# A change to a kernel

A Trainium2 kernel in Tile for eight cores. Each change is traced through the code before it is run; then its result is given, and at the end why.

## The inputs

From the reference program:

~~~python
kernel_name = 'mk_xattn_ffn_d2_seqx_r8_aa58ba'
~~~

The reference program's inputs, by name, type and shape, before any split over the cores:

~~~text
x: bfloat16 [16, 128, 256]
ctx_2048: bfloat16 [16, 128, 256]
mask_Bx1x2048_fk1: bfloat16 [16, 1, 256]
L0_xattn_ssm_kernel: bfloat16 [16, 256]
L0_xattn_D: bfloat16 [16]
L0_ffn_wa: bfloat16 [256, 16]
L0_ffn_rg: bfloat16 [16, 256, 128]
L0_ffn_rgb: bfloat16 [16, 128]
L0_ffn_rw1: bfloat16 [16, 256, 128]
L0_ffn_rb1: bfloat16 [16, 128]
L0_ffn_rw2: bfloat16 [16, 128, 256]
L0_ffn_rb2: bfloat16 [16, 256]
L0_ffn_sg: bfloat16 [2, 256, 128]
L0_ffn_sgb: bfloat16 [2, 128]
L0_ffn_sw1: bfloat16 [2, 256, 128]
L0_ffn_sb1: bfloat16 [2, 128]
L0_ffn_sw2: bfloat16 [2, 128, 256]
L0_ffn_sb2: bfloat16 [2, 256]
L1_xattn_Wq: bfloat16 [128, 128]
L1_xattn_bq: bfloat16 [128]
L1_xattn_Wk: bfloat16 [128, 128]
L1_xattn_bk: bfloat16 [128]
L1_xattn_Wv: bfloat16 [128, 128]
L1_xattn_bv: bfloat16 [128]
L1_ffn_W_fc: bfloat16 [1024, 256]
L1_ffn_W_proj: bfloat16 [256, 1024]
~~~

## The kernel

This version passes the check below. Parts that the changes do not touch are left out, as marked.

~~~python
import concourse.bass as bass
from concourse import mybir
BF = mybir.dt.bfloat16
F32 = mybir.dt.float32
FH = mybir.dt.float16
TSC = 1.0 / 32.0
EUL = 2.718281828459045
ALU = mybir.AluOpType
ACTF = mybir.ActivationFunctionType
AX = mybir.AxisListType
ALLG = [list(range(8))]
NEG = 1.0e6
BIG = 1.0e18
SCL = 8.0 ** -0.5
def input_shard_spec():
    B = ("core_a", "core_b", "hbm")
    return {
        "x": (B, None, None),
        "ctx_2048": (B, None, None),
        "mask_Bx1x2048_fk1": (B, None, None),
        "L1_ffn_W_fc": (B, None),
        "L1_ffn_W_proj": (None, B),
    }
def _ap(ap, dims, off=0):
    return bass.AP(ap.tensor, ap.offset + off, [list(ap.ap[0])] + [list(d) for d in dims])
GENOME = {}
class Bank:
    def __init__(self):
        self.users, self.tile, self.left, self.hold = [], None, 0, {}
    def f32(self, *shape):
        return self._v(self.tile, shape)
    def as_(self, dt, *shape):
        return self._v(self.tile.bitcast(dt), shape)
    def _v(self, ap, shape):
        n = 1
        for d in shape:
            n *= d
        ap = ap[:, 0:n]
        if len(shape) == 1:
            return ap
        names = [f"a{i}" for i in range(len(shape))]
        return ap.rearrange("p (" + " ".join(names) + ") -> p " + " ".join(names), **{n_: d for n_, d in zip(names, shape)})
class Op:
    __slots__ = ("eng", "dur", "fn", "deps", "succ", "alloc", "banks", "prio", "ready", "need", "idx", "lat", "bias", "start", "cls", "name", "mode",
                 "alts", "alt", "lat0")
class Plan:
    CROSS, SAME = 100.0, 127.0
    CAPS = {"x0": 3, "x1": 3, "S": 3, "E": 4, "F": 2}
    def __init__(self):
        self.ops, self.keys, self.bias, self.tag = [], {}, 0.0, {}
        self.all_banks = []
    def add(self, eng, dur, fn, r=(), w=(), a=(), alloc=(), after=(), lat=0.0, cls=None, mode="f", alts=()):
        o = Op()
        o.cls, o.mode, o.name = cls, mode, [k for k in tuple(w) + tuple(a) if isinstance(k, str)]
        o.alts, o.alt, o.alloc, o.idx, o.lat0, o.bias = ((eng, float(dur), fn),) + tuple(alts), 0, tuple(alloc), len(self.ops), lat, self.bias
        deps = set(after)
        for k in r:
            st = self.keys.setdefault(k, [[], [], []])
            deps.update(st[1])
            st[2].append(o)
        for k in a:
            st = self.keys.setdefault(k, [[], [], []])
            deps.update(st[0])
            deps.update(st[2])
            st[1].append(o)
        for k in w:
            st = self.keys.setdefault(k, [[], [], []])
            deps.update(st[1])
            deps.update(st[2])
            self.keys[k] = [[o], [o], []]
        deps.discard(o)
        o.deps, o.succ = sorted(deps, key=lambda d: d.idx), []
        for d in o.deps:
            d.succ.append(o)
        o.banks = tuple(dict.fromkeys(self.tag.get(k, k) for k in tuple(r) + tuple(w) + tuple(a) if isinstance(self.tag.get(k, k), Bank)))
        for b in o.banks:
            if not b.users:
                self.all_banks.append(b)
            b.users.append(o)
        self.ops.append(o)
        return o
    def order(self, nbanks, genome):
        for o in self.ops:
            o.alt = genome[o.idx][1] % len(o.alts) if genome else 0
            o.eng, o.dur, o.fn = o.alts[o.alt]
            o.need, o.ready, o.lat = len(o.deps), 0.0, o.lat0
        for b in self.all_banks:
            b.left, b.hold = len(b.users), {}
        for o in reversed(self.ops):
            o.prio = o.dur + o.lat + max([s_.prio + (self.SAME if s_.eng == o.eng else self.CROSS) for s_ in o.succ], default=0.0)
        for o in self.ops:
            o.prio = 1.0e6 - o.idx if o.eng == "D" else o.prio + o.bias + (genome[o.idx][0] if genome else 0.0)
        free = [(0.0, i) for i in range(nbanks)]
        clock, pend = {}, {}
        for e in "VSGTD":
            clock[e], pend[e] = 0.0, []
        for o in self.ops:
            if o.need == 0:
                pend[o.eng].append(o)
        res, flight, xfer = [], [], 0.0
        bar = next(o for o in self.ops if "scr" in o.name)
        blocked = True
        pmode = "f"
        held = {c: 0 for c in self.CAPS}
        self.occ = [[] for _ in range(nbanks + 1)]
        left = len(self.ops)
        choice = {}
        dirty = set("VSGTD")
        while left:
            best = None
            for e in "VSGTD":
                lst = pend[e]
                if not lst:
                    continue
                if e not in dirty and e != "T":
                    c = choice[e]
                    if c is not None and (best is None or c[0] < best[0]):
                        best = c
                    continue
                cand = []
                ck = clock[e]
                for o in lst:
                    if e == "D" and blocked and o.idx > bar.idx:
                        continue
                    t = ck if ck > o.ready else o.ready
                    for b in o.banks:
                        for e2, te in b.hold.items():
                            if e2 != e and te + self.CROSS > t:
                                t = te + self.CROSS
                    if o.alloc:
                        n = len(o.alloc)
                        if len(free) < n or (o.cls and held[o.cls] + n > self.CAPS[o.cls]):
                            continue
                        t = max(t, free[n - 1][0])
                    cand.append((t, o))
                choice[e] = None
                dirty.discard(e)
                if not cand:
                    continue
                t, o = min(cand, key=lambda c: (c[0], -c[1].prio, c[1].idx))
                while True:
                    near = [c for c in cand if c[1].prio > o.prio and c[0] <= t + 60.0 + (0.6 * o.dur if c[1].prio > o.prio + 2000.0 else 0.0)]
                    if not near:
                        break
                    t, o = max(near, key=lambda c: (c[1].prio, -c[1].idx))
                choice[e] = (t, o)
                if best is None or t < best[0]:
                    best = (t, o)
            assert best is not None, "no operation can run"
            t, o = best
            e = o.eng
            dirty.add(e)
            pend[e].remove(o)
            for b in o.alloc:
                x = free.pop(0)
                b.tile, b.t0, b.cls = x[1], t, o.cls
                if o.cls:
                    held[o.cls] += 1
            if e == "T":
                if o.mode != pmode:
                    o.dur += 109.0
                pmode = o.mode
            end = t + o.dur
            if e == "D":
                xfer = max(t + 1030.0, xfer) + o.dur
                end = t + 379.0
                o.lat = xfer + 1070.0 - end
                flight.append(xfer + 1070.0)
                if len(flight) >= 8:
                    end = max(end, flight[-8])
            clock[e] = end
            o.start = t
            if o is bar:
                blocked = False
            res.append(o)
            left -= 1
            for b in o.banks:
                b.hold[e] = end
                for u in b.users:
                    dirty.add(u.eng)
                b.left -= 1
                if b.left == 0:
                    tf = max([u.start + u.dur for u in b.users]) + self.CROSS
                    if b.tile <= nbanks:
                        free.append((tf, b.tile))
                        free.sort()
                        self.occ[b.tile].append((b.t0, tf))
                    if b.cls:
                        held[b.cls] -= 1
            for s_ in o.succ:
                s_.need -= 1
                s_.ready = max(s_.ready, o.start + 379.0 + o.lat + self.CROSS if e == "D" else 0.0, end + (0.0 if e == "D" else o.lat) + (self.SAME if s_.eng == e else self.CROSS))
                if s_.need == 0:
                    pend[s_.eng].append(s_)
                    dirty.add(s_.eng)
        res.sort(key=lambda o: (o.start, o.idx))
        return res
def kernel(tc, ins, outs):
    nc = tc.nc
    V, S, G, T = nc.vector, nc.scalar, nc.gpsimd, nc.tensor
    ins = {k: v[tuple([slice(None)] * len(v.shape))] for k, v in ins.items()}
    out = outs[0][:, :, :]
    from contextlib import ExitStack
    with ExitStack() as es:
        cp = es.enter_context(tc.tile_pool(name="cp", bufs=1))
        ps = es.enter_context(tc.tile_pool(name="ps", bufs=1, space=bass.MemoryType.PSUM))
        dr = es.enter_context(tc.tile_pool(name="dr", bufs=1, space=bass.MemoryType.DRAM))
        P = Plan()
        NB = 6
        def ct(shape, dt, name):
            return cp.tile(shape, dt, name=name)
        def dve(dur, fn, **k):
            return P.add("V", dur, fn, **k)
        def act(dur, fn, **k):
            return P.add("S", dur, fn, **k)
        def pool(dur, fn, **k):
            return P.add("G", dur, fn, **k)
        def pe(dur, fn, **k):
            return P.add("T", dur, fn, **k)
        def cpy(n, dst, src, half=False, eng="S", **k):
            o = [("S", 50.0 + 0.836 * n, lambda: S.copy(dst(), src())), ("V", (65.0 + 0.52 * n) if half else (65.0 + 1.045 * n), lambda: V.tensor_copy(dst(), src()))]
            if eng == "V":
                o.reverse()
            return P.add(*o[0], alts=o[1:], **k)
        def dma(nbytes, dst, src, w, r=()):
            return P.add("D", max(nbytes / 330.0, 70.0), lambda: nc.sync.dma_start(out=dst, in_=src), w=w, r=r, lat=2000.0)
        def dmas(dst, src, w, nb=8192):
            return dma(nb, dst, src, w)
# ... lines 229 to 232 left out
        scr = dr.tile([16, 384], BF, name="scr")
        cscr = dr.tile([16, 128], BF, name="cscr")
# ... lines 235 to 251 left out
        def load_chunk(kind, st, n):
            nm = f"{kind}{st}"
            g_t = ct([128, n, 2, 128], BF, "wg" + nm)
            u_t = ct([128, n, 2, 128], BF, "wu" + nm)
            d_t = ct([128, n, 256], BF, "wd" + nm)
            for t_, key in ((g_t, "g"), (u_t, "w1")):
                src = ins[f"L0_ffn_{kind}{key}"][st:st + n]
                dma(65536 * n, t_[:].rearrange("p e k f -> p e (k f)"), src.rearrange("e (p k) f -> p e (k f)", k=2), [key + nm])
            dma(65536 * n, d_t[:], ins[f"L0_ffn_{kind}w2"][st:st + n].rearrange("e f d -> f e d"), ["w2" + nm])
            for j in range(n):
                e = st + j + (2 if kind == "r" else 0)
                wmap[e] = (g_t, u_t, d_t, j, nm)
# ... lines 264 to 274 left out
        WA = ct([128, 2, 16], BF, "WA")
# ... lines 276 to 294 left out
        for i in range(8, 16, 4):
            load_chunk("r", i, 4)
        ident = ct([128, 128], BF, "ident")
        identh = ct([128, 128], FH, "identh")
        id32 = ct([128, 128], FH, "id32")
        ones = ct([128, 512], BF, "ones")
        nhalf = ct([128, 1], F32, "nhalf")
        eul = ct([128, 16], F32, "eul")
        sel = ct([128, 16, 128], BF, "sel")
        acc = ps.tile([128, 2, 256], F32, name="acc")
        avt = ps.tile([128, 2, 256], F32, name="avt")
        banks = [ps.tile([128, 512], F32, name=f"bank{i}")[:, :] for i in range(NB)]
# ... lines 307 to 311 left out
        P.bias = 60000.0
        pool(130, lambda: G.memset(ident[:], 0.0), w=["ident"])
        pool(300, lambda: G.affine_select(out=ident[:], in_=ident[:], compare_op=ALU.not_equal, fill=1.0, base=0,
                                          pattern=[[-1, 128]], channel_multiplier=1), w=["ident"])
        dve(102, lambda: V.tensor_copy(identh[:], ident[:]), r=["ident"], w=["identh"])
        dve(102, lambda: V.tensor_scalar(id32[:], ident[:], 1.0 / TSC, None, ALU.mult), r=["ident"], w=["id32"])
        dve(541, lambda: V.memset(ones[:], 1.0), w=["ones"])
        dve(20, lambda: V.memset(nhalf[:], -0.5), w=["nhalf"])
        P.bias = 0.0
# ... lines 321 to 323 left out
        dve(108, lambda: V.memset(e0[0:1, :], 1.0), w=["e0"])
        zt = ct([128, 128], BF, "zt")
        dve(50, lambda: V.memset(zt[:], 0.0), w=["zt"])
        epsl = ct([128, 2], F32, "epsl")
        dve(20, lambda: V.memset(epsl[:, 0:1], 1e-5), w=["epsl"])
# ... lines 329 to 355 left out
        def to_l(src, skeys, dst, dkey, lb, second):
            bk = Bank()
            def f():
                for b in range(2):
                    T.transpose(bk.as_(FH, 2, 128)[:, b, :], src[:, b, lb * 128:(lb + 1) * 128], identh[:])
            pe(220, f, r=list(skeys) + ["identh"], w=[bk], alloc=[bk])
            pv = lambda: bk.as_(FH, 32, 8)
            dv = dst[:, lb, :, :, :].rearrange("p b h i -> p (b h) i")
            cpy(256, lambda: dv[:, :, 0:8], pv, True, r=[bk], w=[dkey + "a"])
            cpy(256, lambda: dv[:, :, 8:16], pv, True, second, r=[bk], w=[dkey + "b"])
# ... lines 366 to 368 left out
                def f(mb=mb, b=b):
                    base = ce[:, mb, b, :, :]
                    in0 = _ap(base, [[16, 16], [0, 8], [1, 8]])
                    in1 = _ap(base, [[16, 16], [1, 8], [1, 8]])
                    V.tensor_tensor(kv[:, mb, :, b, :].rearrange("p h (d i) -> p h d i", d=8), in0, in1, ALU.mult)
# ... lines 374 to 379 left out
        P.bias = 0.0
        pe(263, lambda: T.matmul(acc[:].rearrange("p b l -> p (b l)"), lhsT=ident[:], rhs=xs[:].rearrange("p b l -> p (b l)"),
                                 start=True, stop=False, skip_group_check=True), r=["ident", "xs"], w=["acc0", "acc1"])
        ys = ct([128, 2, 16, 2, 64], FH, "ys")
        for hq in range(4):
            for lb in range(2):
                bk = Bank()
                def f(hq=hq, lb=lb, bk=bk):
                    yp = bk.f32(4, 2, 64)
                    for hh in range(4):
                        h = hq * 4 + hh
                        o = yp[:, hh, :, :]
                        if lb == 0:
                            T.matmul(o, lhsT=Tt[:, h, 0:128], rhs=kv[:, 0, h, :, :], start=True, stop=True)
                        else:
                            T.matmul(o, lhsT=Tt[:, h, 128:256], rhs=kv[:, 0, h, :, :], start=True, stop=False)
                            T.matmul(o, lhsT=Tt[:, h, 0:128], rhs=kv[:, 1, h, :, :], start=False, stop=True)
# ... lines 397 to 407 left out
                    def f(eng=V, b=b, lb=lb, hf=hf):
                        in0 = ys[:, lb, 8 * hf:8 * hf + 8, b, :].rearrange("p h (d j) -> p d h j", d=8)
                        in1 = _ap(qe[:, lb, b, 8 * hf:8 * hf + 8, :], [[1, 8], [16, 8], [1, 8]])
                        eng.tensor_tensor(P1[:, b, lb, :, 8 * hf:8 * hf + 8, :], in0, in1, ALU.mult)
                    dve(335, f, alts=[("G", 1230.0, lambda f=f: f(G))], r=[f"ys{lb}{2 * hf}", f"ys{lb}{2 * hf + 1}", f"qe{lb}a", f"qe{lb}b"], w=[f"P1{b}{lb}{hf}"])
                def f(b=b, lb=lb):
                    for d in range(8):
                        T.matmul(acc[:, b, lb * 128:(lb + 1) * 128], lhsT=P1[:, b, lb, d, :, :].rearrange("p h j -> p (h j)"),
                                 rhs=id32[:], start=False, stop=(lb == 1 and d == 7), skip_group_check=True)
# ... lines 417 to 420 left out
        def f(bkb=bkb):
            for q in range(9):
                T.transpose(bkb.as_(BF, 9, 4)[:, q, :], rows[:, q, :], ident[0:4, 0:4])
        pe(300, f, r=["rowsg0", "rowsg1", "rowsb10", "rowsb11", "ident"], w=[bkb], alloc=[bkb])
        dve(110, lambda bkb=bkb: V.tensor_copy(bc[:], bkb.as_(BF, 9, 4)), r=[bkb], w=["bc"])
        bk = Bank()
        pe(60, lambda bk=bk: T.transpose(bk.as_(BF, 4), mblk[:], ident[0:4, 0:4]), r=["mblk", "ident"], w=[bk], alloc=[bk])
        dve(80, lambda bk=bk: V.tensor_copy(colb[:], bk.as_(BF, 4)), r=[bk], w=["colb"])
        ind = ct([128, 2, 128], BF, "ind")
# ... lines 430 to 443 left out
        def moe_in(b):
# ... lines 445 to 447 left out
            def f():
                for k in range(2):
                    T.transpose(bk.as_(FH, 2, 128)[:, k, :], xn[:, b, :].rearrange("p (d k) -> p k d", k=2)[:, k, :], identh[:])
            pe(220, f, r=[k_("xn"), "identh"], w=[bk], alloc=[bk])
            cpy(256, lambda: xnT[:, b, :, :], lambda: bk.as_(FH, 2, 128), True, r=[bk], w=[k_("xnT")])
            def f():
                for k in range(2):
                    T.matmul(bl.f32(16), lhsT=xnT[:, b, k, :], rhs=WA[:, k, :], start=(k == 0), stop=(k == 1))
            pe(200, f, r=[k_("xnT"), "WA"], w=[bl], alloc=[bl])
            lg, sg = pr[:, b, 1, :], rp[:, b, 0:2]
            dve(81, lambda: V.tensor_copy(lg, bl.f32(16)), r=[bl], w=[k_("lg")])
            dve(85, lambda: V.max(m8[:, b, :], lg), r=[k_("lg")], w=[k_("m8")])
            dve(69, lambda: V.tensor_scalar(sg, m8[:, b, 0:2], -1.0, 85.0, ALU.mult, ALU.min), r=[k_("m8")], w=[k_("sg")])
            pool(664, lambda: G.tensor_tensor(sg, eul[:, 0:2], sg, ALU.pow), r=["eul"], w=[k_("sg")])
# ... lines 462 to 472 left out
            dve(146, lambda: V.scalar_tensor_tensor(cmb[:, b, 2:18], lg, dsum[:, b, 2:3], pr[:, b, 0, :], ALU.add, ALU.mult),
                r=[k_("lg"), k_("w2_"), k_("mk"), "cmbo"], w=[k_("cmb")])
            pe(70, lambda: T.transpose(bm.as_(BF, 128)[0:18, :], cmb[:, b, :], ident[:]), r=[k_("cmb"), "ident"], w=[bm], alloc=[bm])
            dve(131, lambda: V.tensor_copy(cT[0:18, b, :], bm.as_(BF, 128)[0:18, :]), r=[bm], w=[k_("cT")])
            P.bias -= 14000.0
# ... lines 478 to 483 left out
                def f(q=q, bq=bq):
                    for j in range(4):
                        T.matmul(bq.f32(4, 128)[:, j, :], lhsT=sel[:, q * 4 + j, :], rhs=cT[:, b, :], start=True, stop=True)
# ... lines 487 to 500 left out
            def f():
                if b:
                    T.matmul(bk.f32(2, 256)[:, 1, :], lhsT=urow[:, q, :], rhs=ind[:].rearrange("k i t -> k (i t)"), start=True, stop=False,
                             skip_group_check=True)
                for gu, t_ in ((1, u_t), (0, g_t)):
                    for i in range(2):
                        for k in range(2):
                            T.matmul(bk.f32(2, 2, 128)[:, gu, i, :], lhsT=t_[:, j + i, k, :], rhs=xnT[:, b, k, :],
                                     start=(k == 0 and not (b and gu)), stop=(k == 1), skip_group_check=(b == 1))
# ... lines 510 to 547 left out
        def attn_prep():
# ... lines 549 to 553 left out
            def f():
                for i in range(3):
                    T.transpose(bk.as_(BF, 3, 128)[:, i, :], wqkv[:, i, :], ident[:])
            pe(320, f, r=["wqkv0", "wqkv1", "wqkv2", "ident"], w=[bk], alloc=[bk])
            cpy(128, lambda: WvT[:], lambda: bk.as_(BF, 3, 128)[:, 2, :], True, r=[bk], w=["WvT"])
            for p in range(2):
# ... lines 560 to 578 left out
            def f():
                for v in range(4):
                    T.matmul(bv.f32(4)[:, v:v + 1], lhsT=rr(vrow, v), rhs=ones[0:1, 0:1], start=True, stop=True)
            pe(60, f, r=["vrow", "ones"], w=[bv], alloc=[bv])
            dve(70, lambda: V.tensor_copy(vsel[:], bv.f32(4)), r=[bv], w=["vsel"])
            for p in range(2):
                bK = Bank()
                def f(p=p, bK=bK):
                    kps = bK.f32(512)
                    T.matmul(kps, lhsT=rr(WkA, p), rhs=cs[:].rearrange("c b s -> c (b s)"), start=True, stop=False)
                    T.matmul(kps, lhsT=rr(bkA, p), rhs=om[:].rearrange("o b s -> o (b s)"), start=False, stop=True)
# ... lines 590 to 601 left out
            def f():
                vps = bV.f32(4, 128)
                T.matmul(vps, lhsT=e0[:], rhs=brow[:, 2, :].unsqueeze(1).to_broadcast([128, 4, 128]), start=True,
                         stop=False, skip_group_check=True)
                for i in range(4):
                    T.matmul(vps[:, i, :], lhsT=cs[:, i // 2, (i % 2) * 128:(i % 2) * 128 + 128], rhs=WvT[:], start=False,
                             stop=(i == 3), skip_group_check=True)
# ... lines 609 to 624 left out
        def ternary():
            dve(598, lambda: V.tensor_reduce(tsum[:], wt[:], AX.X, ALU.add, apply_absolute_value=True), r=["wt0", "wt1"], w=["tsum"])
            dve(75, lambda: V.tensor_scalar(tsc[:], tsum[:], 1.0 / 64.0, None, ALU.mult), r=["tsum"], w=["tsc"])
            dve(75, lambda: V.tensor_scalar(tsc[:], tsc[:], 1e-8, None, ALU.max), w=["tsc"])
            dve(75, lambda: V.tensor_scalar(tth[:, 0, :], tsc[:], 0.501953125, None, ALU.mult), r=["tsc"], w=["tth0"])
            dve(75, lambda: V.tensor_scalar(tth[:, 1, :], tsc[:], -0.501953125, None, ALU.mult), r=["tsc"], w=["tth1"])
# ... lines 631 to 641 left out
            def f():
                for i in range(4):
                    T.transpose(bk.as_(BF, 4, 128)[:, i, :], tn[:, 2 * i:2 * i + 2, :].rearrange("p a b -> p (a b)"), ident[:])
            pe(430, f, r=["tn", "ident"], w=[bk], alloc=[bk])
            cpy(512, lambda: wsend[:], lambda: bk.as_(BF, 512), True, r=[bk], w=["wsend"])
        def share(after):
            def f():
                with tc.collective(replica_groups=ALLG, shared_outs=[wall[:]], sems=1) as cc:
                    (rv,) = cc.sems
                    cc.remote_dma_broadcast_einops(wall[:], wsend[:], remote_sem=rv, repeat="R p f -> S p R f")
                    cc.wait_inc(rv, 16, acquire=[wall[:]])
            return pool(5000, f, r=["wsend"], w=["wall"], after=after)
# ... lines 654 to 656 left out
        NM = ct([128, 2, 2, 2, 2, 4, 2, 16], BF, "NM")
# ... lines 658 to 662 left out
        for b in range(2):
            for p in range(2):
                pool(455, lambda b=b, p=p: G.memset(NM[:, b, p, :, :, :, :, :], 0.0), w=[f"NMz{b}{p}"])
        def attn_q(b):
            layernorm(acc[:, b, :], f"acc{b}", t3[:, b, :], f"t3{b}", on_act=True)
            cpy(256, lambda: x2[:, b, :], lambda: acc[:, b, :], r=[f"acc{b}"], w=[f"x2{b}"])
            bk = Bank()
            def f():
                for p in range(2):
                    T.matmul(bk.f32(2, 256)[:, p, :], lhsT=rr(WqA, p), rhs=t3[:, b, :], start=True, stop=False)
                    T.matmul(bk.f32(2, 256)[:, p, :], lhsT=rr(bqA, p), rhs=ones[:, 0:256], start=False, stop=True)
            pe(524, f, r=["WqA", "bqA", f"t3{b}", "ones"], w=[bk], alloc=[bk])
            cpy(512, lambda: Qs[:, b, :, :], lambda: bk.f32(2, 256), r=[bk], w=[f"Qs{b}"])
        def attn_max(b, p, v):
            nmk = []
            for w_ in (v, v + 2):
                bks = [Bank(), Bank()]
                def f(w_=w_, bks=bks):
                    for tb in range(2):
                        for hf in range(2):
                            sl = slice(64 * hf, 64 * hf + 64)
                            T.matmul(bks[hf].f32(2, 256)[:, tb, :], lhsT=Qs[sl, b, p, tb * 128:tb * 128 + 128], rhs=Kv[sl, p, w_, b, :],
                                     start=True, stop=True)
                pe(262, f, r=[f"Qs{b}", f"Kv{p}{w_}"], w=bks, alloc=bks, cls="S", mode="r")
                P.bias -= 12000.0
                k = f"NM{b}{p}{w_}"
                nmk.append(k)
                nmk.append(k + "x")
                for hf in range(2):
                    dve(598, lambda w_=w_, hf=hf, bk_=bks[hf]: V.tensor_reduce(
                        NM[:, b, p, v, :, 2 * hf + w_ // 2, v, 8], bk_.f32(2, 256), AX.X, ALU.max, negate=True),
                        r=[bks[hf], f"NMz{b}{p}"], w=[k + ("x" if hf else "")])
                P.bias += 12000.0
            bk = Bank()
            P.bias += 4000.0
            def f():
                q2 = bk.f32(256)
                T.matmul(q2, lhsT=ident[:], rhs=Qs[:, b, p, :], start=True, stop=False, skip_group_check=True)
                for tb in range(2):
                    T.matmul(q2[:, tb * 128:tb * 128 + 128], lhsT=NM[:, b, p, v, tb, :, :, :].rearrange("t g v j -> t (g v j)"), rhs=ident[:],
                             start=False, stop=(tb == 1), skip_group_check=True)
            pe(263, f, r=nmk + ["ident", f"NMz{b}{p}", f"Qs{b}"], w=[bk], alloc=[bk])
            cpy(256, lambda: Qf[:, b, p, v, :], lambda: bk.f32(256), r=[bk], w=[f"Qf{b}{p}{v}"])
            P.bias -= 4000.0
        def attn_start(b):
            pe(263, lambda: T.matmul(avt[:].rearrange("p n t -> p (n t)"), lhsT=e0[:],
                                     rhs=dini[:, b, :, :].rearrange("o n t -> o (n t)"), start=True, stop=False, skip_group_check=True),
               r=["e0", "dini"], w=["av"])
        def attn_exp(b, p, v, after):
            if b == 0 and p == 0:
                pes = Tt[:, 8 * v:8 * v + 8, :].rearrange("p (g s) t -> p g s t", g=4)
            elif b == 0:
                pes = P1[:, v, :, :, :, :].rearrange("p l d h j -> p (l d h j)").bitcast(BF).rearrange("p (g s t) -> p g s t", g=4, s=2)
            elif p == 0:
                pes = kv[:, v, :, :, :].rearrange("p h b i -> p (h b i)").bitcast(BF).rearrange("p (g s t) -> p g s t", g=4, s=2)
            else:
                pes = ys[:, v, :, :, :].rearrange("p h b i -> p (h b i)").bitcast(BF).rearrange("p (g s t) -> p g s t", g=4, s=2)
            for w2 in range(2):
                bks = [Bank(), Bank()]
                w_ = 2 * w2 + v
                def f(w_=w_, bks=bks):
                    for sb in range(2):
                        for hf in range(2):
                            sl = slice(64 * hf, 64 * hf + 64)
                            T.matmul(bks[hf].f32(2, 256)[:, sb, :], lhsT=Kv[sl, p, w_, b, sb * 128:sb * 128 + 128], rhs=Qf[sl, b, p, v, :],
                                     start=True, stop=True)
                pe(262, f, r=[f"Qf{b}{p}{v}", f"Kv{p}{w_}"], w=bks, alloc=bks, after=after, cls="E", mode="r")
                for hf in range(2):
                    g = 2 * hf + w2
                    act(478, lambda g=g, bk=bks[hf], pes=pes: S.activation(pes[:, g, :, :], bk.f32(2, 256), ACTF.Exp, scale=SCL),
                        r=[bks[hf]], w=[f"pe{b}{p}{v}{g}"], after=after)
            r_ = 2 * p + v
            last = (p == 1 and v == 1)
            def f(v=v, pes=pes, r_=r_, last=last):
                for sb in range(2):
                    for n in range(2):
                        for g in range(4):
                            lhsT = Vp[:, 2 * b + sb, g, r_, :] if n == 0 else Op[:, r_, :]
                            T.matmul(avt[32 * g:32 * g + 32, n, :], lhsT=lhsT, rhs=pes[:, g, sb, :],
                                     start=False, stop=last and sb == 1, skip_group_check=True)
            pe(524, f, r=[f"pe{b}{p}{v}{g}" for g in range(4)] + [f"Vp{2 * b}", f"Vp{2 * b + 1}", "Op"], a=["av"], mode="c")
        def attn_out(b):
            ld = ct([128, 256], F32, f"ld{b}")
            le = ct([128, 256], F32, f"le{b}")
            act(264, lambda: S.activation(ld[:], avt[:, 1, :], ACTF.Ln), r=["av"], w=[f"ld{b}"])
            act(264, lambda: S.activation(le[:], ld[:], ACTF.Exp, scale=-1.0), r=[f"ld{b}"], w=[f"le{b}"])
            dve(335, lambda: V.tensor_tensor(le[:], avt[:, 0, :], le[:], ALU.mult), r=["av"], w=[f"le{b}"])
            dve(330, lambda: V.tensor_tensor(x3[:, b, :], le[:], x2[:, b, :], ALU.add), r=[f"le{b}", f"x2{b}"], w=[f"x3{b}"])
        def ffn(b):
            st = ct([128, 6], F32, f"stf{b}")
            mv = ct([128, 2], F32, f"mvf{b}")
            ls = ct([128, 2], F32, f"lsf{b}")
            dve(333, lambda: V.bn_stats(st[:], x3[:, b, :]), r=[f"x3{b}"], w=[f"stf{b}"])
            dve(75, lambda: V.bn_aggr(mv[:], st[:]), r=[f"stf{b}"], w=[f"mvf{b}"])
            act(141, lambda: S.activation(ls[:, 0:1], mv[:, 1:2], ACTF.Ln, bias=epsl[:, 0:1]), r=[f"mvf{b}", "epsl"], w=[f"lsf{b}0"], after=[etab])
            act(141, lambda: S.activation(ls[:, 1:2], ls[:, 0:1], ACTF.Exp, scale=-0.5), r=[f"lsf{b}0"], w=[f"lsf{b}1"])
            dve(323, lambda: V.tensor_scalar(x4n[:, b, :], x3[:, b, :], mv[:, 0:1], ls[:, 1:2], ALU.subtract, ALU.mult),
                r=[f"x3{b}", f"mvf{b}", f"lsf{b}1"], w=[f"x4n{b}"])
            bk = Bank()
            def f():
                for k in range(2):
                    T.transpose(bk.as_(FH, 2, 128)[:, k, :], x4n[:, b, k * 128:(k + 1) * 128], identh[:])
            pe(140, f, r=[f"x4n{b}", "identh"], w=[bk], alloc=[bk])
            xT = ct([128, 2, 128], FH, f"xT{b}")
            cpy(256, lambda: xT[:], lambda: bk.as_(FH, 2, 128), True, r=[bk], w=[f"xT{b}"])
            rl = ct([128, 8, 128], BF, f"rl{b}")
            hh = ct([128, 8, 128], BF, f"hh{b}")
            hs = ct([128, 8, 128], BF, f"hs{b}")
            bs, bo = Bank(), Bank()
            for qt in range(4):
                bz = Bank()
                sl = slice(qt * 2, qt * 2 + 2)
                kk = f"{b}{qt}"
                def f(qt=qt, bz=bz):
                    for j in range(2):
                        hb = qt * 2 + j
                        for k in range(2):
                            T.matmul(bz.f32(2, 128)[:, j, :], lhsT=wall[:, hb, k * 128:(k + 1) * 128], rhs=xT[:, k, :],
                                     start=(k == 0), stop=(k == 1))
                pe(264, f, r=["wall", f"xT{b}"], w=[bz], alloc=[bz], cls="F")
                sq1 = lambda eng, sl=sl: eng.tensor_tensor(hh[:, sl, :], rl[:, sl, :], rl[:, sl, :], ALU.mult)
                sq = lambda eng, sl=sl: eng.tensor_tensor(hs[:, sl, :], hh[:, sl, :], hh[:, sl, :], ALU.mult)
                rf = [("S", 264.0, lambda sl=sl, bz=bz: S.activation(rl[:, sl, :], bz.f32(2, 128), ACTF.Relu)),
                      ("V", 333.0, lambda sl=sl, bz=bz: V.tensor_scalar(rl[:, sl, :], bz.f32(2, 128), 0.0, None, ALU.max))]
                if b and qt % 2:
                    rf.reverse()
                P.add(*rf[0], alts=rf[1:], r=[bz], w=["rl" + kk])
                for src_, dst_, nm_ in ((rl, hh, "hh"), (hh, hs, "hs")):
                    sqs = [("G", 625.0, lambda sl=sl, a_=src_, d_=dst_: G.tensor_tensor(d_[:, sl, :], a_[:, sl, :], a_[:, sl, :], ALU.mult)),
                           ("V", 200.0, lambda sl=sl, a_=src_, d_=dst_: V.tensor_tensor(d_[:, sl, :], a_[:, sl, :], a_[:, sl, :], ALU.mult)),
                           ("S", 307.0, lambda sl=sl, a_=src_, d_=dst_: S.activation(d_[:, sl, :], a_[:, sl, :], ACTF.Square))]
                    k0 = 0 if b == 0 else (1 if nm_ == "hh" else 2)
                    sqs = [sqs[k0]] + [x for i_, x in enumerate(sqs) if i_ != k0]
                    P.add(*sqs[0], alts=sqs[1:], r=[("rl" if nm_ == "hh" else "hh") + kk], w=[nm_ + kk])
            def f():
                for hb in range(8):
                    T.matmul(bs.f32(1), lhsT=hs[:, hb, :], rhs=ones[:, 0:1], start=(hb == 0), stop=(hb == 7))
            pe(250, f, r=[f"hs{b}{i}" for i in range(4)] + ["ones"], w=[bs], alloc=[bs])
            for i in range(2):
                def f(i=i):
                    for hb in range(4 * i, 4 * i + 4):
                        T.matmul(bo.f32(256), lhsT=hh[:, hb, :], rhs=wall[:, hb, 256:512], start=(hb == 0), stop=(hb == 7))
                pe(524, f, r=[f"hh{b}{2 * i}", f"hh{b}{2 * i + 1}", "wall"], w=[bo], alloc=[bo] if i == 0 else [])
            rs = ct([128, 2], F32, f"rsf{b}")
            act(119, lambda: S.activation(rs[:, 0:1], bs.f32(1), ACTF.Ln, bias=epsl[:, 1:2], scale=1.0 / 1024.0), r=[bs, "epsl"], w=[f"rsf{b}"])
            act(119, lambda: S.activation(rs[:, 1:2], rs[:, 0:1], ACTF.Exp, scale=-0.5), w=[f"rsf{b}"])
            dve(396, lambda: V.scalar_tensor_tensor(fin[:, b, :], bo.f32(256), rs[:, 1:2], x3[:, b, :], ALU.mult, ALU.add),
                r=[bo, f"rsf{b}", f"x3{b}"], w=[f"fin{b}"])
            def f():
                with tc.collective(replica_groups=ALLG, shared_outs=[ev[:, b, :, :]], sems=1) as cc:
                    (rv,) = cc.sems
                    cc.remote_dma_broadcast_einops(ev[:, b, :, :], fin[:, b, :], remote_sem=rv, repeat="R p f -> S p R f")
                    cc.wait_inc(rv, 16, acquire=[ev[:, b, :, :]])
            pool(3500, f, r=[f"fin{b}"], w=[f"ev{b}"])
            dma(524288, out.rearrange("(r b) s l -> b s r l", b=2)[b], ev[:, b, :, :], ["out"], [f"ev{b}"])
        P.bias = 30000.0
        moe_in(0)
        P.bias = 20000.0
        moe_in(1)
        for b in range(2):
            for q in range(9):
                P.bias = 8000.0 - 10.0 * q - 4000.0 * b
                expert_pair(b, q)
        P.bias = 10000.0
        attn_prep()
        P.bias = -25000.0
        ternary()
        P.bias = 20000.0
        attn_q(0)
        attn_q(1)
        pw1 = P.keys["rst31"][0]
        etab = act(1283, lambda: S.preload_act_table_set("natural_log_exp_and_others"), w=["table"], after=gelus)
        units = [(b, p, v) for b in range(2) for p in range(2) for v in range(2)]
        for i, u in enumerate(units):
            P.bias = 12000.0 - 100.0 * i
            attn_max(*u)
        share(pw1)
        for i, u in enumerate(units):
            b, p, v = u
            if p == 0 and v == 0:
                P.bias = 0.0
                attn_start(b)
            P.bias = 6000.0 - 100.0 * i
            attn_exp(*u, [etab])
            if p == 1 and v == 1:
                P.bias = 6000.0
                attn_out(b)
                P.bias = 0.0 if b else 7000.0
                ffn(b)
        seq = P.order(NB, [GENOME.get(o.idx, (0.0, 0)) for o in P.ops])
        find = lambda nm: next(o for o in seq if nm in o.name)
        fin_ = lambda o: o.start + o.dur
        holds = {b: [(o.start - 150.0, fin_(o) + 150.0) for o in seq if b in o.banks and o.eng != "T"] for b in (accb, avb)}
        wins = [(fin_(find("xn1")) + 200.0, find("stt31").start - 300.0, acc[:, 1, :], holds[accb])]
        avs = [o for o in seq if "av" in o.name]
        rd = [find("ld0").start, find("ld1").start]
        st0 = [o for o in avs if o.mode == "f"]
        for b in range(2):
            wins.append((fin_(st0[b]) + 10.0, rd[b] - 800.0, avt[:, 0, :], holds[avb]))
        fill = []
        at_ = 500.0
        def target(t0, t1):
            for i, oc in enumerate(P.occ):
                if all(t1 < x0 or t0 > x1 for x0, x1 in oc):
                    return banks[i], 512, True
            for x0, x1, ap, hold in wins:
                if t0 > x0 and t1 < x1 and all(t1 < y0 or t0 > y1 for y0, y1 in hold):
                    return ap, 256, False
            return None, 0, False
        mode_ = "f"
        for o in [o for o in seq if o.eng == "T"]:
            while o.start - at_ > (120.0 if o.mode == "f" == mode_ else 400.0):
                mode_ = "f"
                ap, n, st = target(at_, at_ + 300.0)
                if o.start - at_ < (320.0 if at_ > 4500.0 else 500.0):
                    n = min(n, 128)
                d = max(n, 64) / (1.95 if at_ > 4500.0 else 1.2)
                if ap is not None:
                    fill.append((at_, n, ap, st))
                at_ += d
            at_, mode_ = max(at_, fin_(o)), o.mode
        fill.reverse()
        with tc.manual_schedule():
            for o in seq:
                while fill and fill[-1][0] <= o.start:
                    _, n, ap, st = fill.pop()
                    T.matmul(ap[:, 0:n], lhsT=(ident if st else zt)[:], rhs=ones[:, 0:n], start=st, stop=st, skip_group_check=not st)
                for b in o.alloc:
                    b.tile = banks[b.tile]
                o.fn()
~~~

## The check

Each version is built for the chip and then run in the instruction-level simulator with its race detector on. The run must end, and the outputs must be finite and agree with the reference within bounds. A version can fail by a data race, a semaphore race, a deadlock, NaN or inf, wrong values, a read of memory that it has not written, or a refusal by the build. The simulator fills memory that was never written with NaN and refuses most reads of bytes that still belong to an earlier tile. Tile gives a tile its slot at its first write; tiles of one tag take their slots in the order in which the code first writes them, while other ready work may be reordered; a deadlock over slots is found when the kernel is built.

## Change 1, to the kernel above

~~~diff
--- before.py
+++ after.py
@@ -23,7 +23,88 @@
     }
 def _ap(ap, dims, off=0):
     return bass.AP(ap.tensor, ap.offset + off, [list(ap.ap[0])] + [list(d) for d in dims])
-GENOME = {}
+GENOME = {0: (141602, 0), 1: (-5389, 0), 2: (132948, 0), 3: (-14501, 0), 4: (78870, 0), 5: (-77449, 0), 6: (-222556, 0), 7: (-77138, 0), 8:
+          (-116272, 0), 9: (-208318, 0), 10: (108445, 0), 11: (113174, 0), 12: (118649, 0), 13: (89224, 0), 14: (78645, 0), 15: (87536, 0),
+          16: (27586, 0), 17: (-2442, 0), 18: (37200, 0), 19: (-78479, 0), 20: (73777, 0), 21: (35759, 0), 22: (-12332, 0), 23: (30274, 0),
+          24: (13657, 0), 25: (102680, 0), 26: (-29633, 0), 27: (-35087, 0), 28: (-26890, 0), 29: (-98140, 0), 30: (-104393, 0), 31:
+          (-100270, 0), 32: (-42896, 0), 33: (41764, 0), 34: (-55359, 0), 35: (-66841, 0), 36: (-94176, 0), 37: (-46427, 0), 38: (-88901,
+          0), 39: (-174215, 0), 40: (29607, 0), 41: (61593, 0), 42: (-33062, 0), 43: (-202438, 0), 44: (-203283, 0), 45: (10075, 0), 46:
+          (-4279, 0), 47: (-96032, 0), 48: (111162, 0), 49: (-20806, 0), 50: (42516, 0), 51: (-70919, 0), 52: (-151927, 0), 53: (103935, 0),
+          54: (-204511, 0), 55: (155429, 0), 56: (119977, 0), 57: (-9844, 0), 58: (-78735, 0), 59: (23111, 0), 60: (160159, 0), 61: (53565,
+          0), 62: (259486, 0), 63: (50112, 0), 64: (123401, 0), 65: (51538, 0), 66: (74435, 1), 67: (-126917, 0), 68: (-80247, 0), 69:
+          (-35907, 0), 70: (-129115, 0), 71: (-41185, 1), 72: (-125609, 0), 73: (-79150, 0), 74: (-15795, 0), 75: (200, 0), 76: (56380, 0),
+          77: (-11583, 0), 78: (44412, 0), 79: (50309, 0), 80: (37928, 0), 81: (12021, 0), 82: (92958, 0), 83: (68102, 0), 84: (-7809, 0),
+          85: (-92531, 0), 86: (60661, 0), 87: (6498, 0), 88: (-6114, 0), 89: (65090, 0), 90: (97095, 0), 91: (-81351, 0), 92: (-33659, 0),
+          93: (-48030, 0), 94: (-35964, 0), 95: (-77028, 0), 96: (-34183, 0), 97: (-30835, 0), 98: (31970, 0), 99: (-70270, 0), 100: (65962,
+          0), 101: (-19235, 0), 102: (44030, 0), 103: (-21911, 0), 104: (17495, 0), 105: (19582, 0), 106: (16390, 0), 107: (14194, 1), 108:
+          (-10247, 0), 109: (-87872, 0), 110: (59772, 0), 111: (59340, 0), 112: (17613, 0), 113: (12947, 0), 114: (-29930, 1), 115: (-68888,
+          0), 116: (67565, 0), 117: (-11351, 0), 118: (-122280, 0), 119: (-33772, 0), 120: (48162, 0), 121: (-31036, 0), 122: (-210952, 0),
+          123: (-7157, 0), 124: (-129970, 0), 125: (24662, 0), 126: (-34865, 0), 127: (-1405, 0), 128: (-107310, 0), 129: (-50950, 0), 130:
+          (-16698, 0), 131: (38206, 0), 132: (74461, 0), 133: (82068, 0), 134: (54203, 0), 135: (-16331, 0), 136: (50995, 0), 137: (111150,
+          0), 138: (153231, 0), 139: (117572, 0), 140: (163592, 0), 141: (204401, 0), 142: (185032, 0), 143: (157352, 0), 144: (70142, 0),
+          145: (27234, 0), 146: (27873, 0), 147: (89277, 0), 148: (38410, 0), 149: (18709, 0), 150: (32835, 0), 151: (22621, 0), 152:
+          (65547, 0), 153: (86580, 0), 154: (65849, 0), 155: (39511, 0), 156: (126389, 0), 157: (70626, 0), 158: (95006, 0), 159: (2925, 0),
+          160: (7923, 0), 161: (16065, 0), 162: (22120, 0), 163: (-12159, 0), 164: (-6449, 0), 165: (-1527, 0), 166: (-29645, 0), 167:
+          (2809, 0), 168: (39125, 0), 169: (137083, 0), 170: (231030, 0), 171: (105569, 0), 172: (46226, 0), 173: (-3442, 0), 174: (63293,
+          0), 175: (6673, 0), 176: (1622, 0), 177: (-7563, 0), 178: (12868, 0), 179: (94737, 0), 180: (44394, 0), 181: (56636, 0), 182:
+          (93990, 0), 183: (-12373, 0), 184: (108720, 0), 185: (3475, 0), 186: (7314, 0), 187: (47334, 0), 188: (673, 0), 189: (39003, 0),
+          190: (3265, 0), 191: (-1204, 0), 192: (-10949, 0), 193: (1512, 0), 194: (-2603, 0), 195: (-32450, 0), 196: (7645, 0), 197: (22384,
+          0), 198: (53918, 0), 199: (-95028, 0), 200: (26696, 0), 201: (35919, 0), 202: (5833, 0), 203: (-41469, 0), 204: (2138, 0), 205:
+          (1567, 0), 206: (50439, 0), 207: (30455, 0), 208: (2064, 0), 209: (2834, 0), 210: (2205, 0), 211: (2166, 0), 212: (3000, 0), 213:
+          (3134, 0), 214: (3254, 0), 215: (33822, 0), 216: (3916, 0), 217: (10864, 0), 218: (2926, 0), 219: (4744, 0), 220: (-2810, 0), 221:
+          (-2605, 0), 222: (3542, 0), 223: (19696, 0), 224: (22749, 0), 225: (27014, 0), 226: (34115, 0), 227: (-38069, 0), 228: (20184, 0),
+          229: (20800, 0), 230: (16615, 0), 231: (17812, 0), 232: (3395, 0), 233: (68839, 0), 234: (1626, 0), 235: (-62085, 0), 236: (98,
+          0), 237: (-1535, 0), 238: (4342, 0), 239: (50342, 0), 240: (20121, 0), 241: (-1876, 0), 242: (-39, 0), 243: (-14309, 0), 244:
+          (10798, 0), 245: (28777, 0), 246: (17480, 0), 247: (57037, 0), 248: (42448, 0), 249: (7770, 0), 250: (27694, 0), 251: (14862, 0),
+          252: (9511, 0), 253: (10883, 0), 254: (-1481, 0), 255: (6614, 0), 256: (-13249, 0), 257: (-11514, 0), 258: (-4721, 0), 259:
+          (-54240, 0), 260: (3531, 0), 261: (13034, 0), 262: (450, 0), 263: (3640, 0), 264: (61881, 0), 265: (28531, 0), 266: (396, 0), 267:
+          (8462, 0), 268: (-534, 0), 269: (-17204, 0), 270: (-26920, 0), 271: (20558, 0), 272: (-99851, 0), 273: (5556, 0), 274: (41207, 0),
+          275: (2748, 0), 276: (-8029, 0), 277: (1685, 0), 278: (-17806, 0), 279: (-29238, 0), 280: (-11694, 0), 281: (32345, 0), 282:
+          (-481, 0), 283: (-7169, 0), 284: (-25435, 0), 285: (-1262, 0), 286: (-69503, 0), 287: (25814, 0), 288: (-48, 0), 289: (9322, 0),
+          290: (1287, 0), 291: (52095, 0), 292: (2768, 0), 293: (-44357, 0), 294: (-9812, 0), 295: (18922, 0), 296: (561, 0), 297: (33948,
+          0), 298: (4975, 0), 299: (12245, 0), 300: (-67094, 0), 301: (209, 0), 302: (-1478, 0), 303: (1536, 0), 304: (-30753, 0), 305:
+          (-23409, 0), 306: (4759, 0), 307: (71611, 0), 308: (-2222, 0), 309: (-5390, 0), 310: (-59, 0), 311: (73981, 0), 312: (56569, 0),
+          313: (58221, 0), 314: (-10393, 0), 315: (-100, 0), 316: (2874, 0), 317: (803, 0), 318: (8654, 0), 319: (50070, 0), 320: (4436, 0),
+          321: (-18330, 0), 322: (-4075, 0), 323: (-15485, 0), 324: (9169, 0), 325: (-92589, 0), 326: (21331, 0), 327: (-2032, 0), 328:
+          (-71423, 0), 329: (-105153, 1), 330: (-41771, 0), 331: (-41964, 0), 332: (8090, 0), 333: (-53795, 0), 334: (-57977, 0), 335:
+          (-33200, 0), 336: (94730, 0), 337: (33839, 0), 338: (-45201, 0), 339: (-134640, 0), 340: (2288, 0), 341: (37002, 0), 342: (27008,
+          0), 343: (100798, 0), 344: (91015, 0), 345: (-5628, 0), 346: (-9274, 0), 347: (-115834, 0), 348: (-7340, 0), 349: (27571, 0), 350:
+          (-114866, 0), 351: (51714, 0), 352: (-105417, 0), 353: (21267, 0), 354: (-26441, 0), 355: (2073, 0), 356: (3444, 0), 357: (-2967,
+          0), 358: (157, 0), 359: (4329, 0), 360: (-5315, 1), 361: (-267, 0), 362: (151864, 0), 363: (3915, 0), 364: (24959, 0), 365: (7340,
+          0), 366: (26580, 0), 367: (-12267, 0), 368: (-48008, 0), 369: (-37582, 0), 370: (-111857, 1), 371: (-142345, 1), 372: (-124562,
+          0), 373: (-40985, 0), 374: (-216307, 0), 375: (-47400, 0), 376: (-184079, 0), 377: (-161610, 0), 378: (14602, 0), 379: (-72677,
+          0), 380: (17733, 0), 381: (-99446, 0), 382: (15622, 0), 383: (11049, 0), 384: (-19840, 0), 385: (-3386, 0), 386: (-11411, 0), 387:
+          (-12375, 0), 388: (29278, 0), 389: (42998, 0), 390: (63609, 0), 391: (60290, 0), 392: (6004, 0), 393: (-19290, 0), 394: (20541,
+          0), 395: (-63953, 0), 396: (169938, 0), 397: (11706, 0), 398: (-21846, 0), 399: (-77105, 0), 400: (-133482, 0), 401: (82968, 0),
+          402: (-16049, 0), 403: (-114220, 0), 404: (21490, 0), 405: (45721, 0), 406: (91047, 0), 407: (144579, 0), 408: (138597, 1), 409:
+          (60375, 0), 410: (120288, 0), 411: (69757, 0), 412: (77002, 0), 413: (145699, 0), 414: (35552, 0), 415: (-6378, 0), 416: (-19780,
+          0), 417: (-33431, 0), 418: (118506, 0), 419: (1014, 0), 420: (-2513, 0), 421: (-3606, 0), 422: (-1655, 0), 423: (-4358, 0), 424:
+          (-7900, 0), 425: (66770, 0), 426: (99821, 0), 427: (38378, 0), 428: (2947, 0), 429: (3920, 0), 430: (29404, 0), 431: (7763, 0),
+          432: (27871, 0), 433: (9765, 0), 434: (-15055, 0), 435: (2735, 0), 436: (2312, 0), 437: (2914, 0), 438: (20177, 0), 439: (107, 0),
+          440: (154, 0), 441: (2194, 0), 442: (66103, 0), 443: (-6208, 0), 444: (-35207, 0), 445: (-11701, 0), 446: (-14086, 0), 447:
+          (-12074, 0), 448: (-50517, 0), 449: (9067, 0), 450: (16159, 0), 451: (24881, 0), 452: (5883, 0), 453: (5392, 0), 454: (15754, 0),
+          455: (9612, 0), 456: (38317, 0), 457: (28371, 0), 458: (45031, 0), 459: (8550, 0), 460: (5805, 0), 461: (1221, 0), 462: (3178, 0),
+          463: (15701, 0), 464: (60520, 0), 465: (109256, 0), 466: (72063, 0), 467: (928, 0), 468: (-23937, 0), 469: (-1571, 0), 470: (-300,
+          0), 471: (-12096, 0), 472: (3444, 0), 473: (2684, 0), 474: (14082, 0), 475: (35103, 0), 476: (34537, 0), 477: (11073, 0), 478:
+          (75554, 0), 479: (48598, 0), 480: (21779, 0), 481: (-7728, 0), 482: (-18533, 0), 483: (-8539, 0), 484: (-35341, 0), 485: (-40909,
+          0), 486: (-33319, 0), 487: (-25432, 0), 488: (-29199, 0), 489: (-45285, 0), 490: (-42444, 0), 491: (31084, 0), 492: (-1264, 0),
+          493: (-11963, 0), 494: (-20, 0), 495: (16082, 0), 496: (-514, 0), 497: (3463, 0), 498: (-1151, 0), 499: (2851, 0), 500: (127648,
+          0), 501: (7620, 0), 502: (20391, 0), 503: (-114429, 0), 504: (25130, 0), 505: (-55439, 0), 506: (15067, 0), 507: (47620, 0), 508:
+          (63774, 0), 509: (73804, 0), 510: (71043, 0), 511: (125181, 0), 512: (8260, 0), 513: (8140, 0), 514: (72824, 0), 515: (75321, 0),
+          516: (-3794, 0), 517: (26160, 0), 518: (625, 0), 519: (2068, 0), 520: (-26114, 0), 521: (-58313, 0), 522: (1876, 0), 523: (28688,
+          1), 524: (-92128, 0), 525: (36282, 1), 526: (-63490, 2), 527: (-129262, 0), 528: (-137506, 0), 529: (-26924, 0), 530: (-102524,
+          1), 531: (-113575, 2), 532: (-83652, 0), 533: (-127873, 1), 534: (-26797, 0), 535: (-141794, 1), 536: (-121575, 0), 537: (-14797,
+          1), 538: (-39337, 0), 539: (-201429, 1), 540: (-116640, 0), 541: (-149634, 0), 542: (-21699, 0), 543: (-172049, 0), 544: (-153087,
+          0), 545: (-185397, 0), 546: (-163270, 0), 547: (-213191, 0), 548: (-260008, 0), 549: (-165948, 0), 550: (-151790, 0), 551:
+          (-151985, 0), 552: (-102724, 0), 553: (-105043, 0), 554: (-54509, 0), 555: (-48847, 0), 556: (14556, 0), 557: (2240, 0), 558:
+          (-26623, 0), 559: (-33479, 0), 560: (-10179, 0), 561: (2495, 0), 562: (-41820, 0), 563: (-7444, 0), 564: (-42570, 0), 565: (10119,
+          0), 566: (-32599, 0), 567: (-93007, 0), 568: (-28427, 0), 569: (-41303, 0), 570: (-45176, 0), 571: (-28472, 0), 572: (-36337, 0),
+          573: (-9722, 0), 574: (18729, 0), 575: (25212, 0), 576: (23012, 0), 577: (29733, 0), 578: (90605, 0), 579: (58837, 0), 580:
+          (60784, 0), 581: (141368, 0), 582: (110745, 0), 583: (650, 0), 584: (-47033, 0), 585: (-77421, 0), 586: (-37478, 0), 587:
+          (-106533, 1), 588: (-27942, 0), 589: (59616, 0), 590: (-40477, 0), 591: (-151058, 2), 592: (16685, 0), 593: (8472, 1), 594:
+          (-12716, 0), 595: (-58980, 2), 596: (62349, 0), 597: (93657, 0), 598: (131416, 0), 599: (-62139, 0), 600: (-36160, 0), 601:
+          (49432, 1), 602: (63951, 0), 603: (113574, 0), 604: (193973, 0), 605: (171987, 0), 606: (62884, 0), 607: (93225, 0), 608: (94420,
+          0), 609: (179198, 0), 610: (128696, 0), 611: (115035, 0)}
 class Bank:
     def __init__(self):
         self.users, self.tile, self.left, self.hold = [], None, 0, {}
~~~

### Trace

1. One hunk. `GENOME = {}` becomes a dict with keys 0 to 611, each a pair (priority offset, alternative number). No tile, bank, shape, semaphore or instruction body is edited. Two things move: `o.prio` for every operation off engine "D", and `o.alt` where the second number is not 0. Through them the emitted order, the bank that each `Bank` gets and the filler matmuls all change.

2. Do the keys fit the operations? `seq = P.order(NB, [GENOME.get(o.idx, (0.0, 0)) for o in P.ops])`. Counting from the end, `ffn(b)` adds 7 operations up to the `xT` copy, 4 x 4 for the quarters, then `bs`, two `bo`, two activations, `fin`, the collective and the DMA: 31. With 611 as the last DMA, `ffn(1)` starts at 581 and its `xT` copy is 587, which carries alternative 1 and has two alternatives. The quarters start at 588; 591 and 595 carry 2, and they are the `hs` squares with three alternatives; 593 and 601 carry 1, and they are Relu operations. The numbers line up with a total of 612.

3. Are the chosen alternatives legal? For `cpy`, either `S.copy` or `V.tensor_copy`; both engines read PSUM. In `ffn(1)`, `k0` is 1 for `hh` and 2 for `hs`, so the `hs` list is S, G, V and alternative 2 is V: `V.tensor_tensor` on SBUF tiles. 593 is qt = 1 of b = 1, whose list is reversed, so alternative 1 is the ScalarE Relu from PSUM. The `P1` alternative on G reads `ys` and `qe`, both SBUF, so GpSimd never gets a PSUM operand. The lambdas bind `sl`, `bz`, `f` by default argument, so a late call takes the right slice.

4. Can a priority of -260008 break a dependency? An operation enters `pend` only when `s_.need == 0`, and `s_.ready` is at least the predecessor's end plus 100. Final sorting is by `o.start`, so a successor sorts after its predecessor whatever its priority. DMAs ignore the offset: `o.prio = 1.0e6 - o.idx if o.eng == "D"`. Keyed order holds.

5. What about reuse of bytes under other keys? `attn_exp` writes into `Tt`, `P1`, `kv` and `ys` under the names `pe{b}{p}{v}{g}`. The explicit ties are `after=[etab]` and `after=gelus`. Chain: `Tt`, `kv` feed `ys`; `ys` feeds `P1`; `P1` feeds `acc`; `acc` feeds the normalised `xn`, then `xnT`, then the expert matmuls whose gelus precede `etab`. The collecting of `gelus` is in left-out lines (expert_pair), but the chain is independent of priority. The eight units use distinct halves: `Tt[:, 8 * v...]`, `P1[:, v]`, `kv[:, v]`, `ys[:, v]`. No overlap arises.

6. Does accumulation survive reordering? In `avt`, `attn_start` (w `av`) comes first for each batch, `a=["av"]` operations depend on it, and `attn_out` reads after all of them. The `start=True` matmul covers all 128 partitions and 512 columns. The unit with `stop=last and sb == 1` may now come before others; the Trainium skill's page on PSUM states that `last_mm` acts as 0x0, so later matmuls still add.

7. Bank allocation: can the planner end in `assert best is not None, "no operation can run"`? Allocation waits for `len(free) >= n` and the caps; attn_max takes 2 under a cap of 3, F is capped at 2, and `bs`, `bo` add up to two per batch. Six banks are shared with expert_pair and moe_in, partly left out. The full walk cannot be done here. The offsets have the shape of a search result over this same planner, and a search needs orders that finish, though that is an inference.

8. Are banks handed on safely? A bank is freed at `tf`, past every user's end plus 100, and a new allocation starts at or after `free[n - 1][0]`; emission by start therefore puts the new writer after the old readers, and Tile makes the semaphores from that order. Row-tile pairs write `bks[0]` and `bks[1]`, separate banks, so two row tiles do not share one.

9. Filler matmuls carry no keys. They read `ident`, `zt` and `ones`; who writes these first? `zt` fills lie after `xn1` or after `attn_start`, microseconds in. The `zt` memset is ready at 0, so the earliest-time rule likely runs it early even with a bad offset. It is in place.

10. `ones` and `ident` are tighter: `at_ = 500.0`, and a fill is emitted before the first operation with start at or after its time. Before, `P.bias = 60000.0` placed both memsets at the front. Offsets up to 259486 outweigh that bias. `ones` must only start by about 500, not end. Printed rivals on V at time 0 are `nhalf` (20), `e0` (108), `zt` (50), `epsl` (20): together 198, so these alone leave `ones` starting before 500. On G the `NMz` memsets take 455 each; one of them ahead of `ident` still starts it near 582 (455 + 127 only applies to successors; ready peers follow at 455), two of them would push it to 910.

11. Correcting that: ready peers are not charged 127, so after one `NMz` the `ident` memset starts at 455, inside the limit; two would exceed it. The exact index of `ident` depends on left-out DMA lines, as do memsets for `eul` and `sel`. `ident` has the longest chain of successors, but the offsets could reverse that. The printed lines do not show it happening.

12. Other fills: `start=True` fills go to a bank outside every `occ` interval, so no live data is overwritten. Zero fills on `acc[:, 1, :]` and `avt[:, 0, :]` add 0 in windows recomputed from the new starts; if a window is inverted, none is placed.

13. Collectives: `share` precedes both `ffn` sends through `wall`, and each has its own `sems=1`. All cores emit one program, so the order is the same everywhere.

14. Weighing: keyed order, aliasing, accumulation and engine legality close. The riskiest access is the early fill reading `ident` or `ones` before its memset; the printed rivals on V sum to 198, below 500, and the G side stays open. A planner assert is a lesser risk. The forecast is a pass, with an unwritten read by a filler as the first alternative.

Verdict before the run: it passes the check (chance of passing: 78 in 100).

### Result

The version read memory that it had not written, or went out of bounds.

~~~text
concourse.bass_interp.WorkerFailure: Worker process crashed during simulation: 1 (exit code 1), 2 (exit code 1), 3 (exit code 1), 4 (exit code 1), 5 (exit code 1), 6 (exit code 1), 7 (exit code 1), 8 (exit code 1)
Worker 1 raised RuntimeError: Attempt to read data for sbuf tensor ones_137 (id: 39) accessed memory that's uninitialized
(The other workers' errors are in this exception's `raised`, and on stderr.)
~~~

## Trying a fix

The message says that worker 1 read tile `ones_137` before anything wrote it. Keyed readers list "ones" and sort after its memset. The filler `T.matmul(..., rhs=ones[:, 0:n], ...)` has no key: fills begin at the fixed `at_ = 500.0`. The memset was early only through `P.bias = 60000.0`, which the `GENOME` offsets outweigh. Step 10 summed four printed rivals to 198, but other ready V work, likely in left-out lines, can go first. A fill with a time up to the memset's start is popped before it. The repair must tie fills to the planned writers. Starting `at_` after the writers of `ones` and `ident` does so for every ordering, where a larger bias would not; `zt` has the same slip in `target`.

~~~diff
--- before.py
+++ after.py
@@ -942,5 +942,6 @@
             wins.append((fin_(st0[b]) + 10.0, rd[b] - 800.0, avt[:, 0, :], holds[avb]))
         fill = []
-        at_ = 500.0
+        at_ = max([500.0] + [fin_(o) for o in seq if "ones" in o.name or "ident" in o.name])
+        zt_end = fin_(find("zt"))
         def target(t0, t1):
             for i, oc in enumerate(P.occ):
@@ -948,5 +949,5 @@
                     return banks[i], 512, True
             for x0, x1, ap, hold in wins:
-                if t0 > x0 and t1 < x1 and all(t1 < y0 or t0 > y1 for y0, y1 in hold):
+                if t0 > max(x0, zt_end) and t1 < x1 and all(t1 < y0 or t0 > y1 for y0, y1 in hold):
                     return ap, 256, False
             return None, 0, False
~~~

Each fill time is now at or past the end of the `ones` and `ident` writers, so every writer's start is smaller and it is emitted first; zero fills also follow `zt`. The planned order and banks stay as change 1 gives them, and only fills are dropped or shifted, each still tested against `occ` and `wins`. The remaining risk is an unkeyed dependency in left-out lines that the first fault hid. That the planner finished is shown by the simulation having started. Chance of passing: 88 in 100.

The patched version passed the check.

The pass confirms that the unordered fill was the fault, and the patched version was not run on a chip. Tying fill times to the planned ends of the writers cures it. What is given up is any filler matmul before `ones` and `ident` are planned to be ready. That other V work went ahead of the memset rests partly on left-out lines. The `zt_end` hunk was not tested alone, and an explicit key on the fills was not tried.

## Why change 1 failed

Tile can only order a read behind a write already emitted. For operations in the plan, `r=` and `w=` supply that order; filler matmuls have none, and are emitted as soon as `fill[-1][0] <= o.start`. Before the change, only the bias in `o.prio` protected the early fills. A priority is no dependency, so replacing priorities may remove that protection.

On a chip, harm is unlikely (not run). Early fills use `start=True` on a bank that `occ` shows idle, so the garbage is discarded; zero fills into `acc` or `avt` come only in the later `wins`.

The trace in hindsight. Step 10 went wrong. Step 9 had seen that fills carry no keys; step 10 saw that "`at_ = 500.0`" is fixed and that the offsets outweigh 60000, then leaned on "together 198, so these alone leave `ones` starting before 500". That sum covers only four memsets that happen to be printed; it bounds nothing, since `sel`, `eul` and others also need writers on some engine. It also ignored the rule that lets an operation start up to `t + 60.0 + 0.6 * o.dur` later and still be chosen first on priority (the 0.6 term only for a lead of more than 2000).

What the printed code did show is that no edge or constant ties the memset to 500 once the priorities are replaced. Step 14 kept this as the first alternative but let the partial sum carry the forecast.

Step 9 closed `zt` on its late fills and early ready time, and steps 10 and 11 left `ident` open. No edge tied either memset to the fills; the patched version bounds the fill times for both. The planner assert of step 7 did not occur, since the run reached simulation.

To carry over. When a change re-prioritises a planned order, list the instructions emitted outside the planner's keys and check, for each buffer they read, that something other than the old priorities puts its write first; a sum over some rivals is not such a bound.
